# Conditioned channel projection, then diagonal state-space convolution, each with residual

A Trainium2 kernel in Tile, and a series of changes to it. Each change is traced through the code, then its result is given.

The kernel runs under `tc.manual_schedule()`, so each engine takes its instructions in the order of the code. In the setup and the first loop `batch0` projects the first time segment of 64 batches on PE with weights that `weigh` copies on Pool into four `w1` slots, while Vector and Scalar build the tables `es`, and PE, Scalar and Vector the lag rows, which Pool stores in `kpad`. The second loop, `iteration`, pipelines 64 pairs of segment and channel group: `turn` transposes inputs, `inside` multiplies by a Toeplitz tile that Pool loads with `toeplitz`, `scan` advances the states on Vector, and `outputs` adds their part and merges under the length mask. The projection of the second segment is cut into 128 pieces that `some` threads between those steps. Reads wait on the tracked writes of their tiles, and a tile whose tag is full waits until an earlier tile's last accessor has finished.

## The reference

~~~python
import numpy as np
import jax
import jax.numpy as jnp
def _softmax(x, axis=-1):
    return jax.nn.softmax(x, axis=axis)
def _gelu(x):
    return jax.nn.gelu(x, approximate=True)
def _silu(x):
    return jax.nn.silu(x)
def _sigmoid(x):
    return jax.nn.sigmoid(x)
def _layernorm(x, axis=-1, eps=1e-05):
    m = jnp.mean(x, axis=axis, keepdims=True)
    v = jnp.var(x, axis=axis, keepdims=True)
    return (x - m) / jnp.sqrt(v + eps)
def _scatter_add(tgt, idx, src, axis=0):
    return tgt.at[idx].add(src)
def _segment_sum(src, seg, n):
    return jax.ops.segment_sum(src, seg, n)
kernel_name = 'mk_cond_resid_d2_seqx_r2_135c8f'
def setup_inputs(seed: int=0):
    np.random.seed(seed)
    _w = jnp.asarray
    def _rec_inputs():
        import jax
        import jax.numpy as jnp
        _rk = jax.random.key(seed)
        x = -7.109e-05 + 0.9999 * jax.random.normal(jax.random.fold_in(_rk, 1), (64, 128, 2048), jnp.float32)
        _lenS = 128 - jax.random.randint(jax.random.fold_in(_rk, 7), (64,), 0, max(1, 128 // 4) + 1, jnp.int32)
        _lenS2 = 128 - jax.random.randint(jax.random.fold_in(_rk, 8), (64,), 0, max(1, 128 // 4) + 1, jnp.int32)
        itok_B_0_15 = jax.random.randint(jax.random.fold_in(_rk, 11), (64,), 0, 16, jnp.int32)
        itok_B_78_3631 = jax.random.randint(jax.random.fold_in(_rk, 12), (64,), 78, 1816, jnp.int32)
        return (x, itok_B_0_15, itok_B_78_3631)
    x, itok_B_0_15, itok_B_78_3631 = _rec_inputs()
    def _L0_cond_setup():
        import jax, jax.numpy as jnp
        import numpy as np
        B, C, T = (64, 128, 2048)
        S, D = (16, 128)
        key = jax.random.key(seed)
        k1, k2, k3 = jax.random.split(key, 3)
        x = jax.random.normal(k1, (B, C, T), dtype=jnp.float32)
        condition = jax.random.randint(k2, (B,), 0, S, dtype=jnp.int64)
        bound = float(np.sqrt(6.0 / C))
        weights = jax.random.uniform(k3, (S, C, D), dtype=jnp.float32, minval=-bound, maxval=bound)
        return {'x': x, 'condition': condition, 'weights': weights}
    _L0_cond_all = _L0_cond_setup()
    _L0_cond_in = {k: v for k, v in _L0_cond_all.items() if k in ('weights',)}
    del _L0_cond_all
    def _L1_cond_setup():
        import math
        import jax, jax.numpy as jnp
        import numpy as np
        B, H, N, L = (16, 128, 64, 2048)
        DT_MIN, DT_MAX = (0.001, 0.1)
        def _get_kernel(log_dt, C, log_A_real, A_imag, length):
            dt = jnp.exp(log_dt)
            Cc = C[..., 0] + 1j * C[..., 1]
            A = -jnp.exp(log_A_real) + 1j * A_imag
            dtA = A * dt[:, None]
            Ct = Cc * (jnp.exp(dtA) - 1.0) / A
            P = dtA[:, :, None] * jnp.arange(length, dtype=jnp.float32)
            K = 2.0 * jnp.einsum('hn,hnl->hl', Ct, jnp.exp(P)).real
            return K
        key = jax.random.key(seed)
        ks = jax.random.split(key, 5)
        u = jax.random.normal(ks[0], (B, H, L), dtype=jnp.float32)
        log_dt = jax.random.uniform(ks[1], (H,), dtype=jnp.float32) * (math.log(DT_MAX) - math.log(DT_MIN)) + math.log(DT_MIN)
        C = jax.random.normal(ks[2], (H, N, 2), dtype=jnp.float32)
        log_A_real = jnp.log(0.5 * jnp.ones((H, N), dtype=jnp.float32))
        A_imag = math.pi * jnp.broadcast_to(jnp.arange(N, dtype=jnp.float32), (H, N))
        D = jax.random.normal(ks[3], (H,), dtype=jnp.float32)
        length = jax.random.randint(ks[4], (B,), 1, L + 1, dtype=jnp.int32)
        return {'u': u, 'log_dt': log_dt, 'C': C, 'log_A_real': log_A_real, 'A_imag': A_imag, 'D': D, 'length': length}
    _L1_cond_all = _L1_cond_setup()
    _L1_cond_in = {k: v for k, v in _L1_cond_all.items() if k in ('log_dt', 'C', 'log_A_real', 'A_imag', 'D')}
    del _L1_cond_all
    return {'x': x, 'itok_B_0_15': itok_B_0_15, 'itok_B_78_3631': itok_B_78_3631, 'L0_cond_weights': _L0_cond_in['weights'], 'L1_cond_log_dt': _L1_cond_in['log_dt'], 'L1_cond_C': _L1_cond_in['C'], 'L1_cond_log_A_real': _L1_cond_in['log_A_real'], 'L1_cond_A_imag': _L1_cond_in['A_imag'], 'L1_cond_D': _L1_cond_in['D']}
def reference(x, itok_B_0_15, itok_B_78_3631, L0_cond_weights, L1_cond_log_dt, L1_cond_C, L1_cond_log_A_real, L1_cond_A_imag, L1_cond_D):
    import jax
    import jax.numpy as jnp
    def _L0_cond_ref(x, condition, weights):
        import jax, jax.numpy as jnp
        import numpy as np
        B, C, T = (64, 128, 2048)
        S, D = (16, 128)
        W = weights[condition]
        return jnp.einsum('bct,bcd->bdt', x, W)
    def _L1_cond_ref(u, log_dt, C, log_A_real, A_imag, D, length):
        import math
        import jax, jax.numpy as jnp
        import numpy as np
        B, H, N, L = (16, 128, 64, 2048)
        DT_MIN, DT_MAX = (0.001, 0.1)
        def _get_kernel(log_dt, C, log_A_real, A_imag, length):
            dt = jnp.exp(log_dt)
            Cc = C[..., 0] + 1j * C[..., 1]
            A = -jnp.exp(log_A_real) + 1j * A_imag
            dtA = A * dt[:, None]
            Ct = Cc * (jnp.exp(dtA) - 1.0) / A
            P = dtA[:, :, None] * jnp.arange(length, dtype=jnp.float32)
            K = 2.0 * jnp.einsum('hn,hnl->hl', Ct, jnp.exp(P)).real
            return K
        Bq, Hq, Lq = u.shape
        K = _get_kernel(log_dt, C, log_A_real, A_imag, Lq)
        n = 2 * Lq
        kf = jnp.fft.rfft(K, n=n)
        uf = jnp.fft.rfft(u, n=n)
        y = jnp.fft.irfft(uf * kf[None], n=n)[..., :Lq]
        y = y + u * D[:, None]
        mask = (jnp.arange(Lq)[None, :] < length[:, None]).astype(u.dtype)
        return y * mask[:, None, :]
    x = x + _L0_cond_ref(x, itok_B_0_15, L0_cond_weights)
    x = x + _L1_cond_ref(x, L1_cond_log_dt, L1_cond_C, L1_cond_log_A_real, L1_cond_A_imag, L1_cond_D, itok_B_78_3631)
    return x
_drawn_inputs = setup_inputs
def setup_inputs(seed=0):
    import zlib
    import numpy as np
    out = dict(_drawn_inputs(seed))
    spreads = {'L1_cond_log_A_real': (-0.6931471824645996, 0.2)}
    factors = {}
    for name, (base, spread) in spreads.items():
        noise = np.random.default_rng([zlib.crc32(name.encode()), seed]).standard_normal(out[name].shape)
        drawn = base * np.exp(spread * noise) if base else spread * noise
        out[name] = jnp.asarray(drawn.astype(out[name].dtype))
    for name, factor in factors.items():
        out[name] = (out[name] * factor).astype(out[name].dtype)
    return out
~~~

## The kernel

This version passes the check below.

~~~python
import math
from contextlib import ExitStack
import numpy as np
import concourse.bass as bass
import concourse.tile as tile
from concourse import mybir
from concourse._compat import with_exitstack
from concourse.masks import make_identity
F32 = mybir.dt.float32
I32 = mybir.dt.int32
AF = mybir.ActivationFunctionType
ALU = mybir.AluOpType
PSUM = bass.MemoryType.PSUM
DRAM = bass.MemoryType.DRAM
P = 128
MAGIC = 12582912.0
MAGIC12 = 3072.0
TWO_PI = 6.283185
INV_2PI = 1.0 / (2.0 * math.pi)
INV_2PI_HI = round(INV_2PI * 2**14) / 2**14
INV_2PI_LO = INV_2PI - INV_2PI_HI
LN2_HI = round(math.log(2.0) * 2**14) / 2**14
LN2_LO = math.log(2.0) - LN2_HI
LOG2E = 1.0 / math.log(2.0)
DRE, FHI, FLO, PHI = range(4)
AMP, NAMPX, LR, LI = range(4)
NPAR = 4
Q = 128
SEGS = (1024, 1024)
TP = 4
ATAN = [
    c / (4 * math.pi)
    for c in (
        0.9999993329,
        -0.3332985605,
        0.1994653599,
        -0.1390853351,
        0.0964200441,
        -0.0559098861,
        0.0218612288,
        -0.0040540580,
    )
]
def _weave(*chains):
    chains = list(chains)
    while chains:
        for chain in list(chains):
            if chain in chains and next(chain, chain) is chain:
                chains = [c for c in chains if c is not chain]
            yield
def _exp(V, out, x, k, ki):
    V.tensor_scalar(x, x, -87.0, 88.0, ALU.max, ALU.min)
    yield
    V.tensor_scalar(k, x, LOG2E, MAGIC, ALU.mult, ALU.add)
    yield
    V.tensor_scalar(k, k, MAGIC, None, ALU.subtract)
    yield
    V.scalar_tensor_tensor(x, k, -LN2_HI, x, ALU.mult, ALU.add)
    yield
    V.scalar_tensor_tensor(x, k, -LN2_LO, x, ALU.mult, ALU.add)
    yield
    V.tensor_scalar(out, x, 1.0 / math.factorial(8), None, ALU.mult)
    yield
    V.tensor_scalar(ki, k, 127.0, float(2**23), ALU.add, ALU.mult)
    for d in range(7, 0, -1):
        V.scalar_tensor_tensor(out, out, 1.0 / math.factorial(d), x, ALU.add, ALU.mult)
        yield
    V.scalar_tensor_tensor(out, out, 1.0, ki.bitcast(F32), ALU.add, ALU.mult)
    yield
class _Parameters:
    def __init__(self, nc, pool, psp, wk, ident, log_dt, c_in, log_a_real, a_imag):
        self.nc, self.V, self.psp, self.wk, self.ident = nc, nc.vector, psp, wk, ident
        N = self.N = a_imag.shape[1]
        self.pool = pool
        self.logs = self.new("logs", N + 1)
        nc.scalar.dma_start(self.logs[:, 0:1], log_dt.rearrange("(h o) -> h o", o=1))
        nc.scalar.dma_start(self.logs[:, 1 : N + 1], log_a_real)
        self.aim = self.new("aim")
        nc.scalar.dma_start(self.aim, a_imag)
        self.cc = pool.tile([P, N, 2], F32, tag="cc", name="cc")
        nc.scalar.dma_start(self.cc, c_in)
        self.exps = self.new("exps", N + 1)
        self.dre, self.dim = self.new("dre"), self.new("dim")
        self.fhi, self.flo = self.new("fhi"), self.new("flo")
        self.turns = pool.tile([P, 2, 2, N], F32, tag="turns", name="turns")
        self.trig = pool.tile([P, 2, 2, N], F32, tag="trig", name="trig")
        self.half = self.new("half")
        self.em, self.mag, self.den = self.new("em"), self.new("mag"), self.new("den")
        self.ar, self.ai = self.new("ar"), self.new("ai")
        self.gr, self.gi = self.new("gr"), self.new("gi")
        self.phi = pool.tile([P, 2, N], F32, tag="phi", name="phi")
        self.turn1 = pool.tile([P, 2, N], F32, tag="turn1", name="turn1")
    def new(self, name, n=None, dtype=F32):
        return self.pool.tile([P, n or self.N], dtype, tag=name, name=name)
    def rates(self):
        N, V = self.N, self.V
        yield from _exp(V, self.exps, self.logs, self.new("xl_k", N + 1), self.new("xl_ki", N + 1, I32))
        dt = self.exps[:, 0:1]
        V.tensor_scalar(self.dim, self.aim, dt, None, ALU.mult)
        yield
        V.tensor_scalar(self.dre, self.exps[:, 1 : N + 1], dt, -1.0, ALU.mult, ALU.mult)
        yield
    def frequencies(self):
        V, dim, fhi, flo, turns = self.V, self.dim, self.fhi, self.flo, self.turns
        hi, lo = self.new("hi"), self.new("lo")
        tk = self.pool.tile([P, 2, self.N], F32, tag="tk", name="tk")
        V.tensor_scalar(lo, dim, 4097.0, None, ALU.mult)
        yield
        V.tensor_scalar(fhi, dim, INV_2PI, MAGIC12, ALU.mult, ALU.add)
        V.tensor_tensor(hi, lo, dim, ALU.subtract)
        yield
        V.tensor_scalar(fhi, fhi, MAGIC12, None, ALU.subtract)
        V.tensor_tensor(hi, lo, hi, ALU.subtract)
        yield
        V.tensor_scalar(turns[:, 0, 0, :], fhi, 1.0, None, ALU.mult)
        V.tensor_scalar(turns[:, 0, 1, :], fhi, float(Q), None, ALU.mult)
        V.tensor_tensor(lo, dim, hi, ALU.subtract)
        yield
        V.scalar_tensor_tensor(flo, hi, INV_2PI_HI, fhi, ALU.mult, ALU.subtract)
        V.tensor_scalar(tk, turns[:, 0], MAGIC, MAGIC, ALU.add, ALU.subtract)
        yield
        V.scalar_tensor_tensor(flo, lo, INV_2PI_HI, flo, ALU.mult, ALU.add)
        V.tensor_tensor(turns[:, 0], turns[:, 0], tk, ALU.subtract)
        yield
        V.scalar_tensor_tensor(flo, dim, INV_2PI_LO, flo, ALU.mult, ALU.add)
        yield
        for i, steps in enumerate((1.0, float(Q))):
            V.scalar_tensor_tensor(turns[:, 0, i, :], flo, steps, turns[:, 0, i, :], ALU.mult, ALU.add)
        yield
        V.tensor_scalar(tk, turns[:, 0], MAGIC, MAGIC, ALU.add, ALU.subtract)
        yield
        V.tensor_tensor(turns[:, 0], turns[:, 0], tk, ALU.subtract)
        yield
        V.tensor_scalar(turns[:, 1], turns[:, 0], 0.25, None, ALU.add)
        yield
        V.tensor_scalar(tk, turns[:, 1], MAGIC, MAGIC, ALU.add, ALU.subtract)
        yield
        V.tensor_tensor(turns[:, 1], turns[:, 1], tk, ALU.subtract)
        yield
    def sines(self):
        self.nc.scalar.activation(self.trig, self.turns, AF.Sin, scale=TWO_PI)
        self.nc.scalar.activation(self.half, self.turns[:, 0, 0, :], AF.Sin, scale=TWO_PI / 2)
    def decays(self):
        V, x, em = self.V, self.new("x"), self.em
        V.tensor_scalar(x, self.dre, -32.0, 1.0 / 64, ALU.max, ALU.mult)
        yield
        V.tensor_scalar(em, x, 1.0 / math.factorial(9), None, ALU.mult)
        yield
        for d in range(8, 0, -1):
            V.scalar_tensor_tensor(em, em, 1.0 / math.factorial(d), x, ALU.add, ALU.mult)
            yield
        for _ in range(6):
            V.scalar_tensor_tensor(em, em, 2.0, em, ALU.add, ALU.mult)
            yield
    def inverse(self):
        V, are, aim = self.V, self.exps[:, 1 : self.N + 1], self.aim
        big, tmp, ar, ai, den = self.new("big"), self.new("tmp0"), self.ar, self.ai, self.den
        V.scalar_tensor_tensor(big, aim, -1.0, aim, ALU.mult, ALU.max)
        yield
        V.tensor_tensor(big, big, are, ALU.max)
        yield
        V.reciprocal(big, big)
        yield
        V.scalar_tensor_tensor(ar, are, -1.0, big, ALU.mult, ALU.mult)
        V.tensor_tensor(ai, aim, big, ALU.mult)
        yield
        V.tensor_tensor(den, ar, ar, ALU.mult)
        V.tensor_tensor(tmp, ai, ai, ALU.mult)
        yield
        V.tensor_tensor(den, den, tmp, ALU.add)
        yield
        V.reciprocal(den, den)
        yield
        V.tensor_tensor(den, den, big, ALU.mult)
        yield
    def decay_of_chunk(self):
        arg = self.new("arg")
        self.V.tensor_scalar(arg, self.dre, float(Q), None, ALU.mult)
        yield
        yield from _exp(self.V, self.mag, arg, self.new("xm_k"), self.new("xm_ki", None, I32))
    def gains(self):
        V, trig, half, em = self.V, self.trig, self.half, self.em
        zr, zi, nr, ni = self.new("zr"), self.new("zi"), self.new("nr"), self.new("ni")
        t1, t2, gr, gi = self.new("t1"), self.new("t2"), self.gr, self.gi
        V.tensor_tensor(half, half, half, ALU.mult)
        V.tensor_tensor(zr, em, trig[:, 1, 0, :], ALU.mult)
        V.scalar_tensor_tensor(zi, em, 1.0, trig[:, 0, 0, :], ALU.add, ALU.mult)
        V.scalar_tensor_tensor(zr, half, -2.0, zr, ALU.mult, ALU.add)
        cr, ci = self.cc[:, :, 0], self.cc[:, :, 1]
        V.tensor_tensor(t1, ci, zi, ALU.mult)
        V.tensor_tensor(ni, cr, zi, ALU.mult)
        V.tensor_tensor(nr, cr, zr, ALU.mult)
        V.tensor_tensor(t2, ci, zr, ALU.mult)
        V.tensor_tensor(nr, nr, t1, ALU.subtract)
        V.tensor_tensor(ni, ni, t2, ALU.add)
        V.tensor_tensor(gr, nr, self.ar, ALU.mult)
        V.tensor_tensor(t2, nr, self.ai, ALU.mult)
        V.tensor_tensor(t1, ni, self.ai, ALU.mult)
        V.tensor_tensor(gi, ni, self.ar, ALU.mult)
        V.tensor_tensor(gr, gr, t1, ALU.add)
        V.tensor_tensor(gi, gi, t2, ALU.subtract)
        V.tensor_tensor(gr, gr, self.den, ALU.mult)
        V.tensor_tensor(gi, gi, self.den, ALU.mult)
        yield
    def phases(self):
        V, gr, gi, phi = self.V, self.gr, self.gi, self.phi[:, 0, :]
        a, b, z, zz = self.new("a"), self.new("b"), self.new("z"), self.new("zz")
        sw, neg = self.new("sw"), self.new("neg")
        V.scalar_tensor_tensor(a, gr, -1.0, gr, ALU.mult, ALU.max)
        V.scalar_tensor_tensor(b, gi, -1.0, gi, ALU.mult, ALU.max)
        yield
        V.tensor_tensor(z, a, b, ALU.max)
        V.tensor_tensor(sw, b, a, ALU.is_gt)
        yield
        V.tensor_scalar(z, z, 1e-30, None, ALU.max)
        V.tensor_tensor(a, a, b, ALU.min)
        yield
        V.reciprocal(z, z)
        yield
        V.tensor_tensor(z, z, a, ALU.mult)
        yield
        V.tensor_tensor(zz, z, z, ALU.mult)
        V.tensor_scalar(neg, gr, 0.0, None, ALU.is_lt)
        yield
        V.tensor_scalar(phi, zz, ATAN[7], None, ALU.mult)
        yield
        for d in range(6, 0, -1):
            V.scalar_tensor_tensor(phi, phi, ATAN[d], zz, ALU.add, ALU.mult)
            yield
        V.scalar_tensor_tensor(phi, phi, ATAN[0], z, ALU.add, ALU.mult)
        yield
        for mirror, at in ((sw, 0.125), (neg, 0.25)):
            V.tensor_scalar(a, phi, -2.0, at, ALU.mult, ALU.add)
            yield
            V.tensor_tensor(a, a, mirror, ALU.mult)
            yield
            V.tensor_tensor(phi, phi, a, ALU.add)
            yield
        V.tensor_scalar(a, gi, 0.0, -2.0, ALU.is_lt, ALU.mult)
        yield
        V.scalar_tensor_tensor(phi, a, 1.0, phi, ALU.add, ALU.mult)
        yield
        V.tensor_scalar(self.phi[:, 1, :], phi, 0.25, None, ALU.add)
        yield
    def phase_sines(self):
        self.nc.scalar.activation(self.turn1, self.phi, AF.Sin, scale=TWO_PI)
    def sizes(self):
        V, gr, gi = self.V, self.gr, self.gi
        sin, cos = self.turn1[:, 0, :], self.turn1[:, 1, :]
        self.wr, self.wi = self.new("wr"), self.new("wi")
        p, q, self.amp = self.new("p"), self.new("q"), self.new("amp")
        V.tensor_tensor(p, sin, sin, ALU.mult)
        V.tensor_tensor(q, sin, cos, ALU.mult)
        yield
        V.tensor_scalar(p, p, -4.0, 2.0, ALU.mult, ALU.add)
        V.scalar_tensor_tensor(q, q, 4.0, gi, ALU.mult, ALU.mult)
        yield
        V.tensor_tensor(p, p, gr, ALU.mult)
        yield
        V.tensor_tensor(self.amp, p, q, ALU.add)
        yield
        V.tensor_tensor(self.wr, self.amp, cos, ALU.mult)
        V.scalar_tensor_tensor(self.wi, self.amp, -1.0, sin, ALU.mult, ALU.mult)
        yield
    def steps_of_chunk(self):
        self.lr, self.li = self.new("lr"), self.new("li")
        self.V.tensor_tensor(self.lr, self.mag, self.trig[:, 1, 1, :], ALU.mult)
        self.V.tensor_tensor(self.li, self.mag, self.trig[:, 0, 1, :], ALU.mult)
        yield
    def spread(self, name, *rows):
        N, V = self.N, self.V
        out = self.pool.tile([P, 4, 2, N], F32, tag=name, name=name)
        for i, (src, scale) in enumerate(rows):
            V.tensor_scalar(out[:, i], src.unsqueeze(1).to_broadcast([P, 2, N]), scale, None, ALU.mult)
        return out
    def lay(self, name, rows, n, to, swapped=None):
        ps = self.psp.tile([P, 4, P], F32, tag="tr", name=name, bufs=2)
        for k in range(n):
            self.nc.tensor.transpose(ps[:, k, :], rows[:, k].rearrange("p a n -> p (a n)"), self.ident)
        for f in range(2):
            lanes = slice(f * self.N, (f + 1) * self.N)
            got = ps[lanes, 0:n, :].rearrange("p k (j f d) -> p f k j d", f=2, d=2)
            self.V.tensor_copy(to(lanes, f, n), got[:, f])
            if swapped is not None:
                self.V.tensor_copy(to(lanes, f, n)[:, swapped], got[:, 1 - f, swapped])
    def row(self, table, r0):
        return lambda lanes, f, n: table[lanes, r0 : r0 + n, :].rearrange("p k (j d) -> p k j d", d=2)
    def weight(self, lanes, f, n):
        return self.wk[lanes, 0:n, :, f].rearrange("p k (j d) -> p k j d", d=2)
@with_exitstack
def cond_resid_ssm_kernel(
    ctx: ExitStack,
    tc: tile.TileContext,
    x: bass.AP,
    cond: bass.AP,
    length: bass.AP,
    weights: bass.AP,
    log_dt: bass.AP,
    c_in: bass.AP,
    log_a_real: bass.AP,
    a_imag: bass.AP,
    d_in: bass.AP,
    out: bass.AP,
):
    nc = tc.nc
    ctx.enter_context(tc.manual_schedule())
    B, C, L = x.shape
    S = weights.shape[0]
    N = a_imag.shape[1]
    NS = len(SEGS)
    SL = SEGS[0]
    HL = SL // 2
    KK = HL // Q
    NQ = 2 * KK
    BK = 512
    NP = C // 2
    GP = 8 // KK
    NG = NP // GP
    CG = 2 * GP
    NT = NP // TP
    NE = Q + 1
    KP = 2 * Q
    assert sum(SEGS) == L and set(SEGS) == {SL} and KK == 4
    assert C == P == Q and B == P // 2 and N == P // 2 and TP * Q == BK
    I8 = mybir.dt.uint8
    const = ctx.enter_context(tc.tile_pool(name="const", bufs=1))
    tab = ctx.enter_context(tc.tile_pool(name="tab", bufs=1))
    big = ctx.enter_context(tc.tile_pool(name="big", bufs=10))
    s0 = ctx.enter_context(tc.tile_pool(name="s0", bufs=4))
    dram = ctx.enter_context(tc.tile_pool(name="dram", bufs=1, space=DRAM))
    psp = ctx.enter_context(tc.tile_pool(name="psp", bufs=1, space=PSUM))
    scr = [dram.tile([P, C, HL], F32, tag=f"scr{s}", name=f"scr{s}") for s in range(NS)]
    kpad = dram.tile([C, KP], F32, tag="kpad", name="kpad")
    btd = dram.tile([NG, P, GP * 4 * N], F32, tag="btd", name="btd")
    carry = dram.tile([NP, P, 2, B], F32, tag="carry", name="carry")
    ci = const.tile([1, B], I32, tag="ci", name="ci")
    wres = const.tile([P, S, C], F32, tag="wres", name="wres")
    ident = const.tile([P, P], F32, tag="ident", name="ident")
    ptab = const.tile([P, NPAR, NP], F32, tag="ptab", name="ptab")
    mask = const.tile([P, NS, HL], I8, tag="mask", name="mask")
    xbs, w1s = {}, {}
    BT = 2
    QB = SL // BK
    AHEAD = 9
    WAHEAD = 3
    def fetch(s, n):
        xbs[s, n] = big.tile([P, BT, SL], F32, tag="x", name=f"xb_{s}_{n}")
        src = x[n * BT : (n + 1) * BT, :, s * SL : (s + 1) * SL]
        nc.sync.dma_start(xbs[s, n], src.rearrange("b c t -> c b t"))
    def weigh(s, b):
        w1s[s, b] = s0.tile([P, C], F32, tag="w1", name=f"w1_{s}_{b}")
        at = nc.values_load(
            ci[:, b : b + 1],
            engines=(mybir.EngineType.Pool,),
            min_val=0,
            max_val=S - 1,
            skip_runtime_bounds_check_because="it is clamped above",
        )
        nc.gpsimd.tensor_copy(w1s[s, b], wres[:, bass.ds(at, 1), :].rearrange("p s d -> p (s d)"))
    def project(s, b, q, ps, n_banks=1):
        n, r = divmod(b, BT)
        own = xbs[s, n][:, r, :]
        for k in range(n_banks):
            cols = slice((q + k) * BK, (q + k + 1) * BK)
            nc.tensor.matmul(ps[:, k], w1s[s, b], own[:, cols], start=True, stop=True)
        cols = slice(q * BK, (q + n_banks) * BK)
        nc.scalar.copy(own[:, cols], ps.rearrange("p k t -> p (k t)"))
        if q + n_banks == QB:
            to = scr[s].rearrange("(f b) c t -> b c f t", f=2)[b]
            nc.scalar.dma_start(to, own.rearrange("c (f t) -> c f t", f=2))
            del w1s[s, b]
            if r == BT - 1:
                del xbs[s, n]
    def batch0(b):
        if b % BT == 0 and b // BT + AHEAD < B // BT:
            fetch(0, b // BT + AHEAD)
        if b + WAHEAD < B:
            weigh(0, b + WAHEAD)
        project(0, b, 0, psp.tile([P, QB, BK], F32, tag="y", name=f"p0_0_{b}", bufs=2), QB)
    V = nc.vector
    es = [tab.tile([P, TP, 2, NE], F32, tag=f"e{g}", name=f"e_{g}") for g in range(NT)]
    def par_of(row, g, i):
        return gtab[:, row, g * TP + i : g * TP + i + 1]
    def exps(g):
        for i in range(TP):
            nc.scalar.activation(es[g][:, i, 0, :], steps, AF.Exp, scale=par_of(DRE, g, i))
    early = tc.tile_pool(name="early", bufs=1)
    earlies = early.__enter__()
    gtab = earlies.tile([P, NPAR, NP], F32, tag="gtab", name="gtab")
    wk = earlies.tile([P, 2, NP, 2], F32, tag="wk", name="wk")
    drow = earlies.tile([2, NP], F32, tag="drow", name="drow")
    quarter = earlies.tile([P, 1], F32, tag="quarter", name="quarter")
    steps = earlies.tile([P, NE], F32, tag="steps", name="steps")
    with tc.tile_pool(name="setup", bufs=1) as setup:
        craw = setup.tile([1, B], I32, tag="craw", name="craw")
        nc.scalar.dma_start(craw, cond.rearrange("(o b) -> o b", o=1))
        nc.sync.dma_start(wres, weights.rearrange("s c d -> c s d"))
        par = _Parameters(nc, setup, psp, wk, ident, log_dt, c_in, log_a_real, a_imag)
        make_identity(nc, ident)
        for n in range(AHEAD):
            fetch(0, n)
        cf = setup.tile([1, B], F32, tag="cf", name="cf")
        ck = setup.tile([1, B], F32, tag="ck", name="ck")
        V.memset(quarter, math.pi / 2)
        V.memset(wk, 0.0)
        zero = setup.tile([P, Q], F32, tag="zero", name="zero")
        V.memset(zero, 0.0)
        V.tensor_copy(cf, craw)
        V.tensor_scalar(ck, cf, 0.0, float(S), ALU.is_lt, ALU.mult)
        V.tensor_tensor(cf, cf, ck, ALU.add)
        V.tensor_scalar(cf, cf, 0.0, float(S - 1), ALU.max, ALU.min)
        V.tensor_copy(ci, cf)
        V.tensor_tensor(wres, wres, ident.unsqueeze(1).to_broadcast([P, S, C]), ALU.add)
        for b in range(WAHEAD):
            weigh(0, b)
        li = setup.tile([P, 1], I32, tag="li", name="li")
        with nc.allow_non_contiguous_dma(reason="128 gains and 64 lengths"):
            nc.scalar.dma_start(
                drow.rearrange("c (j d) -> c j d", d=2), d_in.rearrange("(j c d) -> c j d", c=2, d=2)
            )
            for f in range(2):
                nc.scalar.dma_start(li[f * B : (f + 1) * B, :], length.rearrange("(b o) -> b o", o=1))
        nc.scalar.dma_start(kpad[:, Q:KP], zero)
        stepi = setup.tile([P, NE], I32, tag="stepi", name="stepi")
        ti = setup.tile([P, HL], I32, tag="ti", name="ti")
        nc.gpsimd.iota(stepi, [[-1, NE]], base=Q, channel_multiplier=0)
        nc.gpsimd.iota(ti, [[1, HL]], base=0, channel_multiplier=0)
        def run(chain, n=None):
            for _ in chain if n is None else zip(range(n), chain):
                pass
        lf = setup.tile([P, 1], F32, tag="lf", name="lf")
        tf = setup.tile([P, HL], F32, tag="tf", name="tf")
        def masks():
            V.tensor_scalar(drow, drow, 1.0, None, ALU.add)
            V.tensor_copy(lf, li)
            V.tensor_copy(steps, stepi)
            yield
            V.tensor_copy(tf, ti)
            yield
            V.tensor_scalar(tf[B:P], tf[B:P], float(HL), None, ALU.add)
            yield
            for s in range(NS):
                if s:
                    V.tensor_scalar(tf, tf, float(SL), None, ALU.add)
                    yield
                V.tensor_scalar(mask[:, s, :], tf, lf, None, ALU.is_lt)
                yield
        run(par.rates())
        freq = par.frequencies()
        others = _weave(par.decays(), par.decay_of_chunk(), par.inverse())
        run(_weave(freq, others), 32)
        run(freq)
        rows = par.spread("rows1", (par.dre, 1.0), (par.fhi, 1.0), (par.flo, 1.0))
        run(others, 12)
        for b in range(3):
            batch0(b)
        par.sines()
        run(others)
        batch0(3)
        par.lay("ppar_1", rows, 3, par.row(gtab, DRE))
        run(par.gains())
        phases = _weave(par.phases(), masks(), par.steps_of_chunk())
        for b in range(4, 10):
            batch0(b)
            run(phases, 12)
            if b >= 6:
                exps(b - 6)
        run(phases)
        rows = par.spread("rows2", (par.phi[:, 0, :], 1.0))
        par.phase_sines()
        par.lay("ppar_2", rows, 1, par.row(gtab, PHI))
        run(par.sizes())
        batch0(10)
        rows = par.spread("rows3", (par.amp, 1.0), (par.amp, -1.0), (par.lr, 1.0), (par.li, 1.0))
        batch0(11)
        par.lay("ppar_3", rows, 4, par.row(ptab, AMP), swapped=1)
        rows = par.spread("rows4", (par.wr, 1.0), (par.wi, 1.0))
        par.lay("ppar_4", rows, 2, par.weight)
    ts, ks = {}, {}
    tmp = tc.tile_pool(name="tmp", bufs=1)
    tmps = tmp.__enter__()
    def angles(g):
        t = ts[g] = tmps.tile([P, 2, TP, NE], F32, tag="t", name=f"t_{g}", bufs=4)
        a, r = t[:, 0], t[:, 1]
        for i in range(TP):
            V.tensor_scalar(a[:, i, :], steps, par_of(FHI, g, i), None, ALU.mult)
            yield
        V.tensor_scalar(r, a, MAGIC, MAGIC, ALU.add, ALU.subtract)
        yield
        V.tensor_tensor(a, a, r, ALU.subtract)
        yield
        for i in range(TP):
            V.tensor_scalar(r[:, i, :], steps, par_of(FLO, g, i), par_of(PHI, g, i), ALU.mult, ALU.add)
            yield
        V.tensor_tensor(a, a, r, ALU.add)
        yield
        V.tensor_scalar(r, a, MAGIC, MAGIC, ALU.add, ALU.subtract)
        yield
        V.tensor_tensor(a, a, r, ALU.subtract)
        yield
        V.scalar_tensor_tensor(r, a, -1.0, a, ALU.mult, ALU.max)
        later(2, sines, g)
        if g % 4 == 3 and g + 1 < NT:
            for k in range(4):
                later(2 + (k + 1) // 2, exps, g + 1 + k)
        yield
    def sines(g):
        nc.scalar.activation(ts[g][:, 0], ts[g][:, 0], AF.Sin, scale=TWO_PI)
        nc.scalar.activation(ts[g][:, 1], ts[g][:, 1], AF.Sin, bias=quarter, scale=-TWO_PI)
    def products(g):
        V.tensor_tensor(es[g][:, :, 1, :], ts[g][:, 0], es[g][:, :, 0, :], ALU.mult)
        yield
        V.tensor_tensor(es[g][:, :, 0, :], ts[g][:, 1], es[g][:, :, 0, :], ALU.mult)
        del ts[g]
        for lag, step in ((3, lags), (4, keep_lags), (6, gain_lags), (8, store_lags)):
            later(lag, step, g)
        yield
    def lags(g):
        pk = ks[g] = psp.tile([2, TP, Q], F32, tag="tr", name=f"pk_{g}", bufs=2)
        for i in range(TP):
            for part in range(2):
                w = wk[:, part, g * TP + i, :]
                nc.tensor.matmul(pk[:, i, :], w, es[g][:, i, part, 1:NE], start=(part == 0), stop=(part == 1))
    def keep_lags(g):
        krow = tmps.tile([2, TP, Q], F32, tag="krow", name=f"krow_{g}", bufs=3)
        nc.scalar.copy(krow, ks[g])
        ks[g] = krow
    def gain_lags(g):
        last = ks[g][:, :, Q - 1]
        V.tensor_tensor(last, last, drow[:, g * TP : (g + 1) * TP], ALU.add)
    def store_lags(g):
        h0 = 2 * g * TP
        nc.gpsimd.dma_start(kpad[h0 : h0 + 2 * TP, 0:Q].rearrange("(p c) q -> c p q", c=2), ks.pop(g))
    SPAN = 28
    pieces = [(s, b, q) for s in range(1, NS) for b in range(B) for q in range(QB)]
    FILL = 12
    begun = told = done = 0
    def due(i):
        return min(len(pieces), FILL + (len(pieces) - FILL) * (i + 1) // SPAN)
    def some(n):
        nonlocal done
        for s, b, q in pieces[done : done + n]:
            weights_for(done + WAHEAD * QB + 1)
            project(s, b, q, psp.tile([P, 1, BK], F32, tag="tr", name=f"p0_{s}_{b}_{q}", bufs=2))
            done += 1
    def fetches(n):
        nonlocal begun
        while begun < min(n + BT * QB, len(pieces)):
            fetch(pieces[begun][0], pieces[begun][1] // BT)
            begun += BT * QB
    def weights_for(n):
        nonlocal told
        while told < min(n, len(pieces)):
            weigh(*pieces[told][:2])
            told += QB
    plan = {}
    def later(lag, step, g):
        plan.setdefault(now + lag, []).append((step, g))
    def tables():
        for g in range(NT + 2):
            if g < NT:
                yield from angles(g)
            elif g > NT:
                yield from [None] * 12
            if g >= 2:
                yield from products(g - 2)
    making = tables()
    for now in range(12, B + 9):
        if now < B:
            batch0(now)
        for step, g in plan.pop(now, ()):
            step(g)
        for _ in range(6):
            next(making, None)
        if now == 60:
            fetches(FILL)
    assert not plan and next(making, None) is None
    tmp.__exit__(None, None, None)
    early.__exit__(None, None, None)
    s1 = ctx.enter_context(tc.tile_pool(name="s1", bufs=2))
    xs, us, ss, bts, tts, ys = {}, {}, {}, {}, {}, {}
    half = [slice(0, B), slice(B, P)]
    NI = NS * NG
    def seg(i):
        return divmod(i, NG)
    def load(i):
        s, g = seg(i)
        xs[i] = big.tile([P, CG, HL], F32, tag="x", name=f"x_{i}")
        nc.sync.dma_start(xs[i], scr[s][:, g * CG : (g + 1) * CG, :])
    def toeplitz(i):
        s, g = seg(i)
        tts[i] = s1.tile([P, CG, Q], F32, tag="tt", name=f"tt_{i}")
        row = kpad[g * CG : (g + 1) * CG, :]
        nc.gpsimd.dma_start(tts[i], bass.AP(row.tensor, row.offset, [[1, P], [KP, CG], [1, Q]]))
    def input_weights(i):
        s, g = seg(i)
        bts[i] = s1.tile([P, GP, 4, N], F32, tag="bt", name=f"bt_{i}")
        if s > 0:
            nc.sync.dma_start(bts[i].rearrange("p d k m -> p (d k m)"), btd[g])
            return
        pb = psp.tile([P, GP, 4, N], F32, tag="tr", name=f"pb_{i}", bufs=2)
        for d in range(GP):
            pair = g * GP + d
            for part in range(2):
                to = pb[:, d, part : 4 - part : 3 - 2 * part, :]
                nc.tensor.transpose(to, es[pair // TP][:, pair % TP, part, 1:NE], ident)
        nc.scalar.copy(bts[i], pb)
    def keep_weights(i):
        s, g = seg(i)
        if s == 0 and NS > 1:
            nc.sync.dma_start(btd[g], bts[i].rearrange("p d k m -> p (d k m)"))
    def channel(n):
        return n % 2 * 2 + n // 2
    def turn(i, n):
        c = channel(n)
        u = s1.tile([P, KK, P], F32, tag="u", name=f"u_{i}_{n}", bufs=CG + 2)
        tr = psp.tile([P, KK, P], F32, tag="tr", name=f"tr_{i}_{n}", bufs=2)
        for k in range(KK):
            nc.tensor.transpose(tr[:, k, :], xs[i][:, c, k * Q : (k + 1) * Q], ident)
        nc.scalar.copy(u, tr)
        us[i, n] = u
    def states(i):
        s, g = seg(i)
        ss[i] = s1.tile([P, GP, 3, KK + 1, 2, B], F32, tag="s", name=f"s_{i}", bufs=2)
        first = ss[i][:, :, :, 0, 0, :]
        if s == 0:
            nc.gpsimd.memset(first, 0.0)
        else:
            for d in range(GP):
                nc.gpsimd.dma_start(first[:, d, 0:2], carry[g * GP + d])
    def inputs(i, n):
        s, g = seg(i)
        d, c = divmod(n, 2)
        nv = BK - B if s == NS - 1 else BK
        v = psp.tile([P, BK], F32, tag="v", name=f"v_{i}_{n}", bufs=2)
        w = bts[i][:, d, 2 * c : 2 * c + 2, :].rearrange("p k m -> p (k m)")
        nc.tensor.matmul(v[:, 0:nv], w, us[i, n].rearrange("p k r -> p (k r)")[:, 0:nv], start=True, stop=True)
        for part, row in ((0, AMP), (1, NAMPX)):
            lanes = half[c ^ part]
            own = ss[i][half[c], d, part, 1:, :, :].rearrange("p k f b -> p (k f b)")
            amp = ptab[lanes, row, g * GP + d : g * GP + d + 1]
            nc.scalar.activation(own[:, 0:nv], v[lanes, 0:nv], AF.Copy, scale=amp)
    def scan(i, lo, hi):
        s, g = seg(i)
        st = ss[i]
        def times(row, new, src, own, d):
            pair = g * GP + d
            factor = ptab[:, row, pair : pair + 1]
            nc.vector.scalar_tensor_tensor(new[:, d, 0:2], src, factor, own[:, d, 0:2], ALU.mult, ALU.add)
        for m in range(max(lo, 1 if s == 0 else 0), min(hi, NQ if s < NS - 1 else NQ - 1)):
            f, k = divmod(m, KK)
            old, own = st[:, :, :, k, f, :], st[:, :, :, k + 1, f, :]
            new = st[:, :, :, 0, 1, :] if m == KK - 1 else own
            for d in range(GP):
                times(LR, new, old[:, d, 0:2], own, d)
                if d == 0:
                    nc.vector.tensor_scalar(old[:, :, 2], old[:, :, 0], -1.0, None, ALU.mult)
            for d in range(GP):
                times(LI, new, old[:, d, 1:3], new, d)
    def carry_on(i):
        s, g = seg(i)
        if s < NS - 1:
            for d in range(GP):
                nc.gpsimd.dma_start(carry[g * GP + d], ss[i][:, d, 0:2, KK, 1, :])
    def inside(i, n):
        if n % 2 == 0:
            ys[i, n // 2] = psp.tile([P, 2, KK, Q], F32, tag="y", name=f"y_{i}_{n}", bufs=2)
        y = ys[i, n // 2][:, n % 2]
        u = us.pop((i, n))
        for k in range(KK):
            nc.tensor.matmul(
                y[:, k, :], u[:, k, :], tts[i][:, n, :], start=(k == 0), stop=False, skip_group_check=True
            )
    def outputs(i, d):
        s, g = seg(i)
        pair = g * GP + d
        st = ss[i]
        e = es[pair // TP]
        for k in range(KK):
            for part in range(2):
                for c in range(2):
                    nc.tensor.matmul(
                        ys[i, d][:, c, k, :],
                        st[half[c], d, part, k, :, :].rearrange("p f b -> p (f b)"),
                        e[half[c], pair % TP, part, 0:Q],
                        start=False,
                        stop=(part == 1),
                        skip_group_check=True,
                    )
        keep_k = mask[:, s, :].rearrange("r (k t) -> r k t", k=KK)
        nc.vector.copy_predicated(
            xs[i][:, d::2, :].rearrange("r c (k t) -> r c k t", k=KK),
            keep_k.unsqueeze(1).to_broadcast([P, 2, KK, Q]),
            ys.pop((i, d))[:, :, :, ::-1],
        )
    def store(i):
        s, g = seg(i)
        for f in range(2):
            t0 = s * SL + f * HL
            nc.sync.dma_start(out[:, g * CG : (g + 1) * CG, t0 : t0 + HL], xs[i][half[f]])
        del xs[i]
    def iteration(i):
        nxt = i + 1 < NI
        if i + 2 < NI and seg(i + 2)[0] > 0:
            input_weights(i + 2)
        if i + 3 < NI:
            load(i + 3)
        fetches(due(i + 1))
        if nxt:
            toeplitz(i + 1)
            if seg(i + 1)[0] == 0:
                input_weights(i + 1)
            states(i + 1)
        quota = due(i) - done
        for n in range(CG):
            if nxt:
                turn(i + 1, n)
            if nxt and n > 0:
                inputs(i + 1, n - 1)
            if i >= 0:
                inside(i, n)
            some(quota * (n + 1) // CG - quota * n // CG)
        if i > 0:
            store(i - 1)
        if i >= 0:
            carry_on(i)
        if nxt:
            inputs(i + 1, CG - 1)
            keep_weights(i + 1)
            scan(i + 1, 0, 2 if seg(i + 1)[0] == 0 else 1)
        for d in range(GP):
            if i >= 0:
                outputs(i, d)
            if nxt and d == 0:
                scan(i + 1, 2, 3) if seg(i + 1)[0] == 0 else scan(i + 1, 1, 2)
        if nxt:
            scan(i + 1, 3 if seg(i + 1)[0] == 0 else 2, NQ)
    load(0)
    load(1)
    some(8)
    for i in range(-1, NI):
        iteration(i)
    store(NI - 1)
_INS = [
    "x",
    "itok_B_0_15",
    "itok_B_78_3631",
    "L0_cond_weights",
    "L1_cond_log_dt",
    "L1_cond_C",
    "L1_cond_log_A_real",
    "L1_cond_A_imag",
    "L1_cond_D",
]
def kernel(**inputs):
    import concourse.bacc as bacc
    from concourse.bass_utils import run_bass_kernel_spmd
    nc = bacc.Bacc("TRN2", target_bir_lowering=False, num_devices=1)
    arrays, args = {}, []
    for name in _INS:
        a = np.ascontiguousarray(inputs[name])
        arrays[f"in_{name}_dram"] = a
        args.append(nc.dram_tensor(f"in_{name}_dram", a.shape, mybir.dt.from_np(a.dtype), kind="ExternalInput").ap())
    shape = arrays["in_x_dram"].shape
    args.append(nc.dram_tensor("out_0_dram", shape, F32, kind="ExternalOutput").ap())
    with tile.TileContext(nc) as tc:
        cond_resid_ssm_kernel(tc, *args)
    r = run_bass_kernel_spmd(nc, [arrays], core_ids=[0])
    return r.results[0]["out_0_dram"]
~~~

## The check

Each version is built for the chip and then run in the instruction-level simulator with its race detector on. The run must end, and the outputs must be finite and agree with the reference within bounds. A version can fail by a data race (a PSUM bank conflict among them), a semaphore race, a deadlock, NaN or inf, wrong values, a read of memory that it has not written, or a refusal by the build. The simulator fills memory that was never written with NaN and refuses most reads of bytes that still belong to an earlier tile. Tile gives a tile its slot at its first write; tiles of one tag take their slots in the order in which the code first writes them, while other ready work may be reordered; a deadlock over slots is found when the kernel is built.

## Change 1, to the kernel above

~~~diff
--- before.py
+++ after.py
@@ -512,7 +512,7 @@
         yield
         V.tensor_tensor(es[g][:, :, 0, :], ts[g][:, 1], es[g][:, :, 0, :], ALU.mult)
         del ts[g]
-        for lag, step in ((3, lags), (4, keep_lags), (6, gain_lags), (8, store_lags)):
+        for lag, step in ((1, lags), (2, keep_lags), (4, gain_lags), (6, store_lags)):
             later(lag, step, g)
         yield
     def lags(g):
@@ -565,7 +565,7 @@
             if g >= 2:
                 yield from products(g - 2)
     making = tables()
-    for now in range(12, B + 9):
+    for now in range(12, B + 7):
         if now < B:
             batch0(now)
         for step, g in plan.pop(now, ()):
~~~

The change schedules `lags`, `keep_lags`, `gain_lags` and `store_lags` two steps sooner after `products` and ends the loop over `now` two steps sooner. Two things are to be checked: whether both writes of `es[g]` in `products` come before the matmuls of `lags(g)` that read them, and whether `plan` is empty and `making` is exhausted when the loop ends at `B + 7`.

`products(g)` issues the vector write of `es[g][:, :, 1, :]`, yields, issues the write of `es[g][:, :, 0, :]`, and only then calls `later`. The smallest lag is 1, and each step runs `plan.pop(now, ())` before its six `next(making, None)`, so `lags(g)` is traced one step after both writes. Its matmuls read `es[g][:, i, part, 1:NE]` and carry waits on Vector for both parts.

`angles` yields 14 times and `products` twice, so `tables` yields 28 + 14 × 16 + 2 + 14 = 268 times. At six per step from 12, the last `products` ends in step 56, and the next call in that step exhausts `making`. Its entries fall in steps 57, 58, 60 and 62; the last `sines` falls in step 55. `range(12, B + 7)` runs to 70, so `plan` is empty.

The slots rotate. `lags(15)` in step 57 takes the `tr` slot that `keep_lags(13)` read in 55, and `keep_lags(15)` in 58 takes the `krow` slot that `store_lags(12)` sent out in 57.

Verdict: it passes the check.

Result: the version passed the check.

## Change 2, on top of change 1

~~~diff
--- before.py
+++ after.py
@@ -512,7 +512,7 @@
         yield
         V.tensor_tensor(es[g][:, :, 0, :], ts[g][:, 1], es[g][:, :, 0, :], ALU.mult)
         del ts[g]
-        for lag, step in ((1, lags), (2, keep_lags), (4, gain_lags), (6, store_lags)):
+        for lag, step in ((3, lags), (4, keep_lags), (6, gain_lags), (8, store_lags)):
             later(lag, step, g)
         yield
     def lags(g):
~~~

The change sets the lags of `lags`, `keep_lags`, `gain_lags` and `store_lags` to 3, 4, 6 and 8, and leaves the loop's end at `B + 7`. Two things are to be checked: whether the last `store_lags` entry in `plan` falls due before the loop ends, and whether the three `krow` slots suffice for the rows held between `keep_lags` and `store_lags`.

`tables` yields 14 times in each of 16 `angles`, twice in each of 16 `products`, and 12 times as padding, which makes 268. At six per step from 12, the last `later` calls of `products` are made in step 56. The lags 3, 4, 6 and 8 put their entries in steps 59, 60, 62 and 64. `range(12, B + 7)` ends with step 70, so every entry is popped and `not plan` holds.

A `krow` row is written by the scalar copy in `keep_lags(g)` and last read by the Pool DMA in `store_lags(g)`, four steps later. The `products` of groups 12 to 15 end in steps 51, 53, 54 and 56, so the copies stand in 55, 57, 58 and 60 and the DMAs in 59, 61, 62 and 64. The copy for group 15 needs the slot of group 12, whose DMA is issued in step 59 and waits for nothing that this copy makes.

For earlier groups the third-next copy comes at least six steps later, again after the DMA. Three slots suffice.

Verdict: it passes the check.

Result: the version passed the check.

## Change 3, on top of change 1

~~~diff
--- before.py
+++ after.py
@@ -349,13 +349,7 @@
         nc.sync.dma_start(xbs[s, n], src.rearrange("b c t -> c b t"))
     def weigh(s, b):
         w1s[s, b] = s0.tile([P, C], F32, tag="w1", name=f"w1_{s}_{b}")
-        at = nc.values_load(
-            ci[:, b : b + 1],
-            engines=(mybir.EngineType.Pool,),
-            min_val=0,
-            max_val=S - 1,
-            skip_runtime_bounds_check_because="it is clamped above",
-        )
+        at = nc.gpsimd.value_load(ci[:, b : b + 1], min_val=0, max_val=S - 1)
         nc.gpsimd.tensor_copy(w1s[s, b], wres[:, bass.ds(at, 1), :].rearrange("p s d -> p (s d)"))
     def project(s, b, q, ps, n_banks=1):
         n, r = divmod(b, BT)
@@ -540,7 +534,6 @@
     def some(n):
         nonlocal done
         for s, b, q in pieces[done : done + n]:
-            weights_for(done + WAHEAD * QB + 1)
             project(s, b, q, psp.tile([P, 1, BK], F32, tag="tr", name=f"p0_{s}_{b}_{q}", bufs=2))
             done += 1
     def fetches(n):
@@ -574,6 +567,7 @@
             next(making, None)
         if now == 60:
             fetches(FILL)
+            weights_for(FILL)
     assert not plan and next(making, None) is None
     tmp.__exit__(None, None, None)
     early.__exit__(None, None, None)
@@ -706,6 +700,7 @@
         if i + 3 < NI:
             load(i + 3)
         fetches(due(i + 1))
+        weights_for(due(i + 2))
         if nxt:
             toeplitz(i + 1)
             if seg(i + 1)[0] == 0:
~~~

The change reads the condition with `nc.gpsimd.value_load` and moves `weights_for` from `some` to step 60 and the head of `iteration`. Two things are to be checked: whether each of the four `w1` slots that `weigh` needs ahead of `toeplitz(i + 1)` is freed by a `project` that precedes `inside(i + 1, 0)`, and whether every `w1s[s, b]` is written before its `project`.

A batch holds its `w1` slot from `weigh` until its pieces 2b and 2b + 1 are projected, so with four slots `weigh(1, b)` waits for the matmuls of batch b − 4. The running targets are due(3) = 28, due(4) = 32, due(5) = 36 and due(6) = 12 + 116 × 7 // 28 = 41. `iteration(4)` starts with `told` at 36; `weights_for(41)` weighs batches 18, 19 and 20, and `toeplitz(5)` follows on Pool.

`iteration(4)` projects pieces 28 to 31, which frees batches 14 and 15 for 18 and 19. `weigh(1, 20)` needs batch 16, pieces 32 and 33. In `iteration(5)`, `inside(5, 0)` precedes piece 32 and reads `tts[5]`; matmuls start in program order, as the Trainium skill's page "TensorE: Matmul & The Clock Gate" states. Batches 16 to 19 hold all four slots, Pool waits at `weigh(1, 20)`, `toeplitz(5)` stands behind it, and PE waits at `inside(5, 0)`. The circle is closed.

The second place holds: `some(8)` projects below `FILL`, to which step 60 raised `told`; `iteration(i)` projects below due(i), and `told` already reaches due(i + 2).

Verdict: it deadlocks.

Result: the version deadlocked.

~~~text
DeadlockException: Deadlock detected!
Tile w1_1_20_3082 (needed by I-3092, InstTensorCopy from kernel.py::353) is waiting for a slot of tag 'w1' of pool 's0' (bufs=4); all of that tag's slots are held by w1_1_16_2873, w1_1_17_2884, w1_1_18_3060, w1_1_19_3071.
If the tiles on a line above must be live at the same time, raise bufs= for their tag or give some of them another tag.
  line 761, in kernel: with tile.TileContext(nc) as tc:
~~~

## Change 4, to the kernel above

~~~diff
--- before.py
+++ after.py
@@ -574,6 +574,7 @@
             next(making, None)
         if now == 60:
             fetches(FILL)
+            weights_for(FILL)
     assert not plan and next(making, None) is None
     tmp.__exit__(None, None, None)
     early.__exit__(None, None, None)
@@ -706,6 +707,7 @@
         if i + 3 < NI:
             load(i + 3)
         fetches(due(i + 1))
+        weights_for(due(i + 2))
         if nxt:
             toeplitz(i + 1)
             if seg(i + 1)[0] == 0:
~~~

The change adds calls of `weights_for` at step 60 and in each `iteration` before `toeplitz`, and keeps the call in `some`. Two things are to be checked: whether the `store_lags` DMAs queued on Pool after step 60 can issue without a `project` that waits on them, and whether the `w1` slots `weigh` requests before `toeplitz(i + 1)` come free without `tts[i + 1]`.

At step 60 `weights_for(FILL)` weighs batches 0 to 5. Batches 4 and 5 wait for pieces 0 to 3, projected in `some(8)`. Behind them on Pool stand `store_lags` of groups 13, 14 and 15, from steps 61, 62 and 64. The last scalar copy into `krow`, `keep_lags(15)` in step 60, needs of the stores only `store_lags(12)` from step 59, already ahead on Pool. Pieces 0 to 3 need `w1`, `xbs` and `tr`, none held by those stores, so the first place holds.

In `iteration(i)` the head raises `told` to at least due(i + 2), and the call in `some` asks for no more than due(i) + 6. With due(3) = 28, due(4) = 32, due(5) = 36 and due(6) = 41, `iteration(4)` takes `told` from 36 to 42 and weighs batches 18, 19 and 20 ahead of `toeplitz(5)`.

Its pieces 28 to 31 free batches 14 and 15 only. `weigh(1, 20)` needs batch 16, whose pieces 32 and 33 come on PE after `inside(5, 0)`. That reads `tts[5]`, whose DMA is behind `weigh(1, 20)` on Pool. Batches 16 to 19 hold all four slots, and nothing moves.

Verdict: it deadlocks.

Result: the version deadlocked.

~~~text
DeadlockException: Deadlock detected!
Tile w1_1_20_2578 (needed by I-2582, InstTensorCopy from kernel.py::359) is waiting for a slot of tag 'w1' of pool 's0' (bufs=4); all of that tag's slots are held by w1_1_16_2393, w1_1_17_2398, w1_1_18_2568, w1_1_19_2573.
If the tiles on a line above must be live at the same time, raise bufs= for their tag or give some of them another tag.
  line 768, in kernel: with tile.TileContext(nc) as tc:
~~~

## Change 5, on top of change 1

This one passes the check and is taken as given; later changes start from it.

~~~diff
--- before.py
+++ after.py
@@ -349,13 +349,7 @@
         nc.sync.dma_start(xbs[s, n], src.rearrange("b c t -> c b t"))
     def weigh(s, b):
         w1s[s, b] = s0.tile([P, C], F32, tag="w1", name=f"w1_{s}_{b}")
-        at = nc.values_load(
-            ci[:, b : b + 1],
-            engines=(mybir.EngineType.Pool,),
-            min_val=0,
-            max_val=S - 1,
-            skip_runtime_bounds_check_because="it is clamped above",
-        )
+        at = nc.gpsimd.value_load(ci[:, b : b + 1], min_val=0, max_val=S - 1)
         nc.gpsimd.tensor_copy(w1s[s, b], wres[:, bass.ds(at, 1), :].rearrange("p s d -> p (s d)"))
     def project(s, b, q, ps, n_banks=1):
         n, r = divmod(b, BT)
~~~

## Change 6, on top of change 5

~~~diff
--- before.py
+++ after.py
@@ -568,6 +568,7 @@
             next(making, None)
         if now == 60:
             fetches(FILL)
+            weights_for(FILL)
     assert not plan and next(making, None) is None
     tmp.__exit__(None, None, None)
     early.__exit__(None, None, None)
@@ -700,6 +701,7 @@
         if i + 3 < NI:
             load(i + 3)
         fetches(due(i + 1))
+        weights_for(due(i + 2))
         if nxt:
             toeplitz(i + 1)
             if seg(i + 1)[0] == 0:
~~~

The change calls `weights_for(FILL)` at step 60 and `weights_for(due(i + 2))` near the head of `iteration`, beside the existing call in `some`. Two things are to be checked: whether Pool can obtain every `w1` slot requested there before PE reaches an `inside` that needs the `toeplitz` queued behind, and whether `told` lets each batch be weighed exactly once, before its `project`.

Each batch takes two pieces and one of four `w1` slots, so `weigh(1, b)` waits for pieces 2b − 8 and 2b − 7. At step 60 batches 4 and 5 wait for pieces 0 to 3, which `some(8)` projects before any `inside`. At the head of `iteration(3)`, due(5) = 36 ends with batch 17, which needs pieces 26 and 27, projected in that same iteration.

`iteration(4)` asks for due(6) = 12 + 116 × 7 // 28 = 41, one more than a multiple of four would give. `told` goes from 36 to 42, and Pool receives `weigh` for batches 18, 19 and 20, then `toeplitz(5)`. The iteration projects pieces 28 to 31, enough for 18 and 19. Batch 20 needs pieces 32 and 33, which PE meets after `inside(5, 0)`. That matmul needs `tts[5]`, `tts[5]` needs Pool past `weigh(1, 20)`, and Pool needs one of the slots held by batches 16 to 19.

`told` advances by `QB` for every `weigh`, so each batch is weighed once and ahead of its `project` in the code. The circle over slots alone stops the build.

Verdict: it deadlocks.

Result: the version deadlocked.

~~~text
DeadlockException: Deadlock detected!
Tile w1_1_20_3082 (needed by I-3092, InstTensorCopy from kernel.py::353) is waiting for a slot of tag 'w1' of pool 's0' (bufs=4); all of that tag's slots are held by w1_1_16_2873, w1_1_17_2884, w1_1_18_3060, w1_1_19_3071.
If the tiles on a line above must be live at the same time, raise bufs= for their tag or give some of them another tag.
  line 762, in kernel: with tile.TileContext(nc) as tc:
~~~
